# A change to a kernel

A Trainium2 kernel in raw Bass. Each change is traced through the code before it is run; then its result is given, and at the end why.

## The inputs

From the reference program:

~~~python
kernel_name = 'mk_macaron_d1_jaxref_r8_b2c473'
_drawn_inputs = setup_inputs
def setup_inputs(seed: int=0):
    np.random.seed(seed)
    _w = jnp.asarray
    def _L0_attn_setup():
        import jax, jax.numpy as jnp
        import numpy as np
        HIDDEN = 512
        HEAD_DIM = 128
        N_Q_HEADS = 32
        N_KV_HEADS = 8
        SLIDING_WINDOW = 128
        ROPE_THETA = 10000.0
        BATCH, SEQ = (1, 256)
        def _rope(t, pos):
            d = t.shape[-1]
            half = d // 2
            inv_freq = ROPE_THETA ** (-jnp.arange(half, dtype=jnp.float32) / half)
            ang = pos[:, None].astype(jnp.float32) * inv_freq[None, :]
            cos = jnp.cos(ang)[None, :, None, :]
            sin = jnp.sin(ang)[None, :, None, :]
            t1, t2 = (t[..., :half], t[..., half:])
            return jnp.concatenate([t1 * cos - t2 * sin, t1 * sin + t2 * cos], axis=-1)
        key = jax.random.key(seed)
        ks = jax.random.split(key, 5)
        w_scale = HIDDEN ** (-0.5)
        return {'x': jax.random.normal(ks[0], (BATCH, SEQ, HIDDEN), jnp.float32), 'wq': jax.random.normal(ks[1], (HIDDEN, N_Q_HEADS * HEAD_DIM), jnp.float32) * w_scale, 'wk': jax.random.normal(ks[2], (HIDDEN, N_KV_HEADS * HEAD_DIM), jnp.float32) * w_scale, 'wv': jax.random.normal(ks[3], (HIDDEN, N_KV_HEADS * HEAD_DIM), jnp.float32) * w_scale, 'wo': jax.random.normal(ks[4], (N_Q_HEADS * HEAD_DIM, HIDDEN), jnp.float32) * w_scale}
    _L0_attn_in = _L0_attn_setup()
    def _L0_ffn_setup():
        import jax, jax.numpy as jnp
        import numpy as np
        B, S, D, O, E, R = (2, 512, 512, 512, 8, 16)
        TOP_K = 2
        SCALING = 32.0 / 16.0
        key = jax.random.key(seed)
        k = jax.random.split(key, 6)
        x = jax.random.normal(k[0], (B, S, D), dtype=jnp.float32)
        W_base = jax.random.normal(k[1], (O, D), dtype=jnp.float32) * 0.02
        b_base = jax.random.normal(k[2], (O,), dtype=jnp.float32) * 0.02
        W_router = jax.random.normal(k[3], (E, D), dtype=jnp.float32) * 0.01
        lora_A = jax.random.normal(k[4], (E, R, D), dtype=jnp.float32) * (1.0 / np.sqrt(D))
        lora_B = jax.random.normal(k[5], (E, O, R), dtype=jnp.float32) * 0.02
        return {'x': x, 'W_base': W_base, 'b_base': b_base, 'W_router': W_router, 'lora_A': lora_A, 'lora_B': lora_B}
    _L0_ffn_in = _L0_ffn_setup()
    _d = {'L0_attn_x': _L0_attn_in['x'], 'L0_attn_wq': _L0_attn_in['wq'], 'L0_attn_wk': _L0_attn_in['wk'], 'L0_attn_wv': _L0_attn_in['wv'], 'L0_attn_wo': _L0_attn_in['wo'], 'L0_ffn_W_base': _L0_ffn_in['W_base'], 'L0_ffn_b_base': _L0_ffn_in['b_base'], 'L0_ffn_W_router': _L0_ffn_in['W_router'], 'L0_ffn_lora_A': _L0_ffn_in['lora_A'], 'L0_ffn_lora_B': _L0_ffn_in['lora_B']}
    _x0 = _d['L0_attn_x']
    _d['L0_attn_x'] = jax.random.normal(jax.random.fold_in(jax.random.key(seed), 1), (4, 256, 512), dtype=_x0.dtype)
    del _x0
    return _d
def setup_inputs(seed=0):
    import zlib
    import numpy as np
    out = dict(_drawn_inputs(seed))
    spreads = {}
    factors = {}
    for name, (base, spread) in spreads.items():
        noise = np.random.default_rng([zlib.crc32(name.encode()), seed]).standard_normal(out[name].shape)
        drawn = base * np.exp(spread * noise) if base else spread * noise
        out[name] = jnp.asarray(drawn.astype(out[name].dtype))
    for name, factor in factors.items():
        out[name] = (out[name] * factor).astype(out[name].dtype)
    return out
~~~

## The kernel

This version passes the check below. Parts that the changes do not touch are left out, as marked.

~~~python
from contextlib import ExitStack
import numpy as np
import concourse.bass as bass
import concourse.mybir as mybir
from concourse.alu_op_type import AluOpType as ALU
F32 = mybir.dt.float32
F32R = mybir.dt.float32r
I32 = mybir.dt.int32
ACT = mybir.ActivationFunctionType
P = 128
BATCH, SEQ, HID = 4, 256, 512
TOK = BATCH * SEQ
NT = TOK // P
KT = HID // P
HEADS, KV, DH = 32, 8, 128
G = HEADS // KV
WINDOW = 128
EXPERTS, RANK, OUT = 8, 16, 512
# ... lines 19 to 36 left out
    before = sum(LAST_HALVES[0]) if last and hf else 0
# ... lines 38 to 49 left out
assert WINDOW == P and SEQ == 2 * P and OUT == HID and G * DH == HID
# ... lines 51 to 65 left out
def macaron(nc, x_in, wq, wk, wv, wo, w_base, b_base, w_router, lora_a, lora_b, ident_in, mask_in, side_in, rope_in, out):
    ctx = ExitStack()
    with ctx:
        def sb(name, shape, dt=F32):
            return ctx.enter_context(nc.sbuf_tensor(name, shape, dt))
        def sem(name):
            return ctx.enter_context(nc.semaphore(name))
        x = sb("x", [P, NT, HID])
        xnT = [sb(f"xnT_{s}", [P, KT, TOK], F32R) for s in ("hi", "lo")]
# ... lines 75 to 82 stand in the diff
        raw = sb("raw", [P, RING, HID])
        wq_s = [sb(f"wq_{s}", [P, KT, G * DH], F32R) for s in ("hi", "lo")]
        wk_s = [sb(f"wk_{s}", [P, KT, DH], F32R) for s in ("hi", "lo")]
        wv_s = [sb(f"wv_{s}", [P, KT, DH], F32R) for s in ("hi", "lo")]
        wo_s = [sb(f"wo_{s}", [P, G, HID], F32R) for s in ("hi", "lo")]
        q = [sb(f"q_{s}", [P, 2, G, HALF], F32R) for s in ("hi", "lo")]
# ... lines 89 to 95 left out
        pT_both = sb("pT_hi_lo", [P, 2, 3, G, P], F32R)
        pT = [pT_both[:, s, :, :, :] for s in range(2)]
        oT = [sb(f"oT_{s}", [P, 2, 2, G, P], F32R) for s in ("hi", "lo")]
# ... lines 99 to 113 left out
        ebuf = sb("ebuf", [P, 2, 2, 16])
        etop = sb("etop", [P, 2, 8])
        two = sb("two", [P, 2, 8])
        rest = sb("rest", [P, 2, 16])
        esum = sb("esum", [P, 2])
        einv = sb("einv", [P, 2])
# ... lines 120 to 125 stand in the diff
        A, S, T, O, C = bank[0:2], bank[2:4], bank[4], bank[5:7], bank[7]
        OUTB = [[[bank[4], bank[5]], [bank[6], bank[7]]], [[bank[0], bank[1]], [bank[6], bank[7]]]]
# ... lines 128 to 134 stand in the diff
            if ln == 1 and t >= 6 or ln == 2 and t >= 2:
                return bank[4 + t % 2]
            return A[t % 2]
        def xn_buf(ln, t):
            if ln == 1:
                return (prob, sm)[t % 2][:, :, P:3 * P]
            return swap[:, t % 2, :].rearrange("p (a n) -> p a n", a=2)
        ident_landed, tables_landed = sem("ident_landed"), sem("tables_landed")
        x_landed = [sem(f"x_landed{i}") for i in range(NT // 2)]
        w_landed = [sem(f"ffn_w_landed{i}") for i in range(4)]
        la_landed, lbr_landed, b_landed = sem("lora_a_landed"), sem("lora_b_landed"), sem("bias_landed")
        preset, warm_ready = sem("preset"), sem("warm_up_ready")
        prep_tr, prep_hi, prep_lo = sem("prep_transposed"), sem("prep_hi"), sem("prep_lo")
        kept, refetched = sem("wb_kept"), sem("wb_refetched")
# ... lines 149 to 155 stand in the diff
        out_done, x_out = sem("ffn_out_done"), sem("ffn_x_done")
        stored = sem("stored")
        raw_landed = [sem(f"raw_landed{i}") for i in range(RING)]
        conv_hi, conv_lo = sem("w_hi_done"), sem("w_lo_done")
        a_done, a_free = sem("proj_done"), sem("proj_bank_read")
        vcopy_done, vdiff_done, vt_done = sem("vT_copied"), sem("vT_diff"), sem("v_transposed")
        swap_done, t2_done, sum_done = sem("swap_done"), sem("sin_done"), sem("rope_sum_done")
        qhi_done, qlo_done, vhi_done = sem("qk_hi"), sem("qk_lo"), sem("v_hi")
        part_done = sem("part_scores_done")
        s_done, min_done, exp_done = sem("scores_done"), sem("min_done"), sem("exp_done")
        rinv_done, norm_done = sem("rinv_done"), sem("norm_done")
        parted, mask_turn = sem("pT_parted"), sem("mask_turn")
        t_done, pthi_done, ptlo_done = sem("pT_done"), sem("pT_hi"), sem("pT_lo")
        pv_done, othi_done, otlo_done = sem("pv_done"), sem("oT_hi"), sem("oT_lo")
        c_done, x_added = sem("wo_done"), sem("attn_x_done")
        def wait(eng, s, n):
            if not isinstance(n, int) or n > 0:
                eng.wait_ge(s, n)
# ... lines 174 to 191 left out
        def rstd_steps(engine, then, t0, t1):
            vr, y, a, b = var[:, t0:t1], rstd[:, t0:t1], nt1[:, t0:t1], nt2[:, t0:t1]
            then(engine.tensor_scalar(vr, mv[:, t0:t1, 1], EPS, None, ALU.add))
            then(engine.tensor_scalar(y.bitcast(I32), vr.bitcast(I32), -0.5, RSQRT_MAGIC, ALU.mult, ALU.add))
            for _ in range(NEWTON):
                then(engine.tensor_tensor(a, y, y, ALU.mult))
                if engine is nc.vector:
                    then(engine.scalar_tensor_tensor(b, a, -0.5, vr, ALU.mult, ALU.mult))
                    then(engine.scalar_tensor_tensor(y, b, 1.5, y, ALU.add, ALU.mult))
                else:
                    then(engine.tensor_tensor(b, a, vr, ALU.mult))
                    then(engine.tensor_scalar(b, b, -0.5, 1.5, ALU.mult, ALU.add))
# ... lines 204 to 206 left out
        def _(sp):
# ... lines 208 to 214 left out
            lbv = rot[:, 0, :].rearrange("p (c e r) -> p c e r", c=OUT // P, e=EXPERTS)
            for c in range(OUT // P):
# ... lines 217 to 226 left out
            def group(g, last):
# ... lines 228 to 230 left out
                for kind, i in order:
# ... lines 232 to 234 left out
                    elif kind == "o":
                        sp.wait_ge(conv_lo, wq_lo(g, i))
                        off, src = i, wo[bass.ds(g * (G * DH) + i * DH, DH), :]
                    elif kind == "q":
# ... lines 239 to 244 left out
            sp.wait_ge(prep_tr, 6)
# ... lines 246 to 254 left out
            with sp.Fori(1, KV - 1) as g:
                group(g, False)
            group(KV - 1, True)
            sp.wait_ge(kept, 32)
            sp.wait_ge(s_done, SLOTS * (2 * KV - 1))
# ... lines 260 to 262 left out
            for t in range(NT):
                sp.wait_ge(x_out, NT + t + 1)
# ... lines 265 to 267 left out
        def _(pool):
            nc.gpsimd.memset(bias_rows[0:33, :].bitcast(F32), 0.0).then_inc(preset, 1)
            nc.gpsimd.memset(one_rows[0:33, :].bitcast(F32), 0.0).then_inc(preset, 1)
            pool.wait_ge(preset, 2)
            for r in (0, 32):
                nc.gpsimd.memset(one_rows[r:r + 1, :].bitcast(F32), 1.0).then_inc(preset, 1)
            pool.wait_ge(preset, 4)
# ... lines 275 to 280 stand in the diff
                                        ALU.subtract).then_inc(bias_lo, 1)
                pool.wait_ge(bias_lo, 1)
            steps = [0]
            def then(ins):
                steps[0] += 1
                ins.then_inc(pool_step, 1)
                pool.wait_ge(pool_step, steps[0])
            def norm_rstd(ln, t0, t1):
                pool.wait_ge(aggr, NT * ln + t1)
                then(nc.gpsimd.tensor_scalar(shift[:, t0:t1], mv[:, t0:t1, 0], -1.0, None, ALU.mult))
                rstd_steps(nc.gpsimd, then, t0, t1)
                nc.gpsimd.tensor_tensor(shift[:, t0:t1], shift[:, t0:t1], rstd[:, t0:t1], ALU.mult).then_inc(rstd_done, 1)
# ... lines 293 to 304 left out
            def p_part(u, s):
# ... lines 306 to 308 left out
                nc.gpsimd.affine_select(pT_both[:, :, 2, h, :], pT_both[:, :, 1, h, :].bitcast(F32),
                                        pattern=[[0, 2], [1, P]], compare_op=ALU.is_ge, fill=zero,
                                        base=0, channel_multiplier=-1).then_inc(parted, 1)
            def rope_lo(j, m, par):
                r = 5 * j + m
                hi = k[0][:, par, :] if m == 0 else q[0][:, par, m - 1, :]
                lo = k[1][:, par, :] if m == 0 else q[1][:, par, m - 1, :]
                pool.wait_ge(qhi_done, r + 1)
                nc.gpsimd.tensor_tensor(lo, rot[:, m % 2, :], hi.bitcast(F32), ALU.subtract).then_inc(qlo_done, 1)
            def weights(g, hf, s, last):
                if hf == 0 and s == 4:
                    for i in range(G):
                        split_lo(wo_pos(g, i), (6 + i) % RING, wo_s[0][:, i, :], wo_s[1][:, i, :])
# ... lines 322 to 327 left out
                    split_lo(wv_pos(g + 1), (6 + 9) % RING, wv_s[0][:, :, :], wv_s[1][:, :, :])
            def group(g, first, last):
                for hf in range(2):
                    for s in range(SLOTS):
                        split, m = (ended(first, last, hf, c) for c in (s - 1, s))
                        if m is not None and m < 5:
# ... lines 334 to 339 stand in the diff
                            rope_lo(target(g, last, hf), split, 1 if last else 1 - hf)
                        weights(g, hf, s, last)
            norm_rstd(0, 2, 4)
            split_bias()
            norm_rstd(0, 4, NT)
            split_lo(0, 0, wk_s[0][:, :, :], wk_s[1][:, :, :])
            norm_rstd(1, 0, 2)
            for i in range(KT - 1):
                split_lo(1 + i, (1 + i) % RING, wq_s[0][:, i, :], wq_s[1][:, i, :])
            norm_rstd(1, 2, 4)
            split_lo(KT, KT % RING, wq_s[0][:, KT - 1, :], wq_s[1][:, KT - 1, :])
            norm_rstd(1, 4, 6)
# ... lines 352 to 354 left out
                    rope_sin(0, m)
                if m:
                    rope_lo(0, m - 1, 0)
            group(0, True, False)
            with pool.Fori(1, KV - 1) as g:
# ... lines 360 to 365 stand in the diff
            for c in range(OUT // P):
                act.dma_start(raw[:, c, :], wbv[:, c, :]).then_inc(w_landed[c], 16)
            for r in range(2):
                act.dma_start(b_stage[r], b_base.rearrange("(a n) -> a n", a=1)).then_inc(b_landed, 16)
            def prepare_router():
                act.wait_ge(prep_tr, 1)
                nc.scalar.activation(ar[0][:, :, 0:ER], bank[2][:, :].rearrange("p (t n) -> p t n", t=KT),
                                     ACT.Copy).then_inc(prep_hi, 1)
                act.wait_ge(prep_tr, 2)
                nc.scalar.activation(ar[0][:, :, ER:ARW], bank[3][:, 0:KT * EXPERTS].rearrange("p (t n) -> p t n", t=KT),
                                     ACT.Copy).then_inc(prep_hi, 1)
            def prepare_dense(lo, hi):
                for d in range(lo, hi):
                    act.wait_ge(prep_tr, 3 + d)
                    nc.scalar.activation(wb[0][:, d, :], bank[4 + d][:, :], ACT.Copy).then_inc(prep_hi, 1)
            def prepare_lora_b():
                act.wait_ge(prep_tr, 7)
                nc.scalar.activation(lb[0][:, :], bank[6][:, :], ACT.Copy).then_inc(prep_hi, 1)
                act.wait_ge(b_landed, 32)
# ... lines 385 to 390 stand in the diff
                nc.scalar.activation(xnT[0][:, :, t * P:(t + 1) * P],
                                     xt_bank(ln, t)[:, :].rearrange("p (c n) -> p c n", c=KT), ACT.Copy).then_inc(xhi_done, 1)
            def xn(ln, t):
                i = NT * ln + t
                wait(act, tr_done, i - 1)
                nc.scalar.activation(xn_buf(ln, t), x[:, t, :].rearrange("p (a n) -> p a n", a=2), ACT.Identity,
                                     bias=shift[:, t:t + 1], scale=rstd[:, t:t + 1]).then_inc(xn_done, 1)
            def ht_hi(f, pr):
                p = 4 * f + pr
                act.wait_ge(ht_done, p + 1)
                wait(act, out_done, NT * f + 2 * (pr - 1))
                nc.scalar.activation(oT[0][:, pr % 2, 0, 0:2, :], ht_bank(f, pr)[:, 0:2 * P].rearrange("p (i n) -> p i n", i=2),
                                     ACT.Copy).then_inc(hthi_done, 1)
            def router_copy(f, pr):
                p = 4 * f + pr
                act.wait_ge(ar_done, p + 1)
                for i in range(2):
                    last = nc.scalar.activation(ar_part[:, i, :], S[i][:, ARW:2 * ARW], ACT.Copy)
# ... lines 409 to 415 left out
            def split_hi(n, slot, count, dst):
# ... lines 417 to 420 left out
                nc.scalar.activation(dst, src, ACT.Copy).then_inc(conv_hi, 1)
            def weights(g, hf, s, last, part):
                def count(off):
                    return 2 * g + (6 + off) // RING + 1
                if hf == 0 and s == 4:
                    for i in part:
                        wait(act, c_done, 8 * g)
                        split_hi(wo_pos(g, i), (6 + i) % RING, count(i), wo_s[0][:, i, :])
# ... lines 429 to 438 left out
            def rope_swap(j, m):
                r = 5 * j + m
                act.wait_ge(a_done, 6 * j + m + 1)
                wait(act, sum_done, {0: r, 1: r - 2}.get(m, r - 1))
                half = DH // 2
                for a, b in ((0, half), (half, 0)):
                    last = nc.scalar.activation(swap[a:a + half, m % 2, :], A[m % 2][b:b + half, :], ACT.Copy)
                    last.then_inc(swap_done, 1) if a else None
            def rope_hi(j, m, par):
                r = 5 * j + m
                hi = k[0][:, par, :] if m == 0 else q[0][:, par, m - 1, :]
                act.wait_ge(sum_done, r + 1)
                wait(act, s_done, SLOTS * (j - 1))
                nc.scalar.activation(hi, rot[:, m % 2, :], ACT.Copy).then_inc(qhi_done, 1)
            def v_copy(j):
                act.wait_ge(a_done, 6 * j + 6)
                act.wait_ge(sum_done, 5 * j + 4)
                nc.scalar.activation(v_half(swap[:, 1, :], 0), v_half(A[1][:, :], 0), ACT.Copy).then_inc(vcopy_done, 1)
            def v_hi(j, par):
                act.wait_ge(vt_done, j + 1)
                wait(act, pv_done, 4 * (j - 1))
                nc.scalar.activation(v[0][:, par, :, :], A[1][:, :].rearrange("p (t n) -> p t n", t=HT),
                                     ACT.Copy).then_inc(vhi_done, 1)
            def softmax_exp(u, s):
                act.wait_ge(min_done, u + 1)
                for i, (lo, hi) in enumerate(((0, P), (P, 2 * P))):
                    src = S[s % 2][:, 2 * P:3 * P] if i else sm[:, s % 2, 0:P]
                    last = nc.scalar.activation(S[s % 2][:, lo:hi], src, ACT.Exp,
                                                bias=nmax[:, s % 2, i:i + 1], scale=-1.0,
                                                accum_out=rsum[:, s % 2, i:i + 1])
                last.then_inc(exp_done, 1)
            def p_hi(u, s, beta):
                act.wait_ge(t_done, u + 1)
                wait(act, pv_done, 2 * beta)
                nc.scalar.activation(pT[0][:, 0:2, s % G, :], T[:, 0:2 * P].rearrange("p (c n) -> p c n", c=2),
                                     ACT.Copy).then_inc(pthi_done, 1)
            def o_hi(beta, par):
                for i in range(2):
                    act.wait_ge(pv_done, 2 * beta + i + 1)
                    wait(act, c_done, 2 * (beta - 1))
                    nc.scalar.activation(oT[0][:, par, i, :, :], O[i][:, :].rearrange("p (h n) -> p h n", h=G),
                                         ACT.Copy).then_inc(othi_done, 1)
            def group(g, first, last):
                for hf in range(2):
                    for s in range(SLOTS):
                        u, beta, b = 16 * g + 8 * hf + s, 4 * g + 2 * hf + s // G, s // G
# ... lines 485 to 492 left out
                        elif m is not None:
                            rope_swap(target(g, last, hf), m)
                        if not (start and s == 0):
                            p_hi(u - 1, s - 1, beta - (s % G == 0))
                        if last and hf == 1 and s == 2:
                            act.wait_ge(sum_done, 5 * 2 * KV)
                            act.wait_ge(vt_done, 2 * KV)
                            act.wait_ge(rstd_done, 6)
# ... lines 501 to 505 left out
                        if last and hf == 1 and s == 7:
                            act.wait_ge(rstd_done, 7)
                            xn(2, 2)
                            xn(2, 3)
                        if s % G == 1 and not (start and b == 0):
                            o_hi(beta - 1, (b + 1) % 2)
                        if split is not None and split < 5:
# ... lines 513 to 522 left out
            act.wait_ge(rstd_done, 1)
            act.wait_ge(xn_done, 2)
            xn(0, 2)
            router_exp(0, 0)
            xn(0, 3)
            x_hi(0, 2)
            x_hi(0, 3)
            prepare_lora_b()
            ht_hi(0, 0)
            router_copy(0, 1)
            router_exp(0, 1)
            act.wait_ge(rstd_done, 2)
            xn(0, 4)
            xn(0, 5)
            split_hi(0, 0, 1, wk_s[0][:, :, :])
            x_hi(0, 4)
            x_hi(0, 5)
            ht_hi(0, 1)
            router_copy(0, 2)
            xn(0, 6)
# ... lines 543 to 548 left out
            ht_hi(0, 2)
            act.wait_ge(rstd_done, 3)
# ... lines 551 to 557 left out
            act.wait_ge(rstd_done, 4)
            xn(1, 2)
            xn(1, 3)
            ht_hi(0, NT // 2 - 1)
            x_hi(1, 2)
            x_hi(1, 3)
            act.wait_ge(rstd_done, 5)
# ... lines 565 to 570 left out
            act.wait_ge(shift_done, 1)
            xn(1, 6)
            xn(1, 7)
            rope_swap(0, 1)
            rope_hi(0, 0, 0)
            rope_swap(0, 2)
            rope_hi(0, 1, 0)
            x_hi(1, 6)
            x_hi(1, 7)
            rope_swap(0, 3)
            rope_hi(0, 2, 0)
            rope_swap(0, 4)
            rope_hi(0, 3, 0)
            v_copy(0)
            rope_hi(0, 4, 0)
            group(0, True, False)
            with act.Fori(1, KV - 1) as g:
                group(g, False, False)
            group(KV - 1, False, True)
            p_hi(16 * KV - 1, SLOTS - 1, 4 * KV - 1)
            o_hi(4 * KV - 1, 1)
            router_copy(1, 0)
            router_exp(1, 0)
# ... lines 594 to 604 stand in the diff
                    x_hi(2, 2 * pr + 2)
                    x_hi(2, 2 * pr + 3)
            ht_hi(1, NT // 2 - 1)
        @block.vector
        def _(dve):
            steps = [0]
# ... lines 611 to 614 left out
            def norm_stats(ln, t):
                if ln == 0 and t % 2 == 0:
                    dve.wait_ge(x_landed[t // 2], 16)
                elif ln == 1:
                    dve.wait_ge(x_out, t + 1)
                elif ln == 2:
                    dve.wait_ge(x_added, 8 * (KV - 1) + t + 1)
                then(nc.vector.bn_stats(stats[:, t, :], x[:, t, :]))
                nc.vector.bn_aggr(mv[:, t, :], stats[:, t, :]).then_inc(aggr, 1)
            def norm_rstd(ln, t0, t1):
                dve.wait_ge(aggr, NT * ln + t1)
                rstd_steps(nc.vector, then, t0, t1)
                if ln:
                    nc.vector.scalar_tensor_tensor(shift[:, t0:t1], mv[:, t0:t1, 0], -1.0, rstd[:, t0:t1],
                                                   ALU.mult, ALU.mult).then_inc(shift_done, 1)
            def norm(ln, t0, t1):
                for t in range(t0, t1):
                    norm_stats(ln, t)
                norm_rstd(ln, t0, t1)
            def xn(ln, t):
                nc.vector.tensor_scalar(xn_buf(ln, t), x[:, t, :].rearrange("p (a n) -> p a n", a=2), mv[:, t, 0:1], rstd[:, t:t + 1],
                                        ALU.subtract, ALU.mult).then_inc(xn_done, 1)
# ... lines 637 to 642 left out
            def router(f, pr):
# ... lines 644 to 646 left out
                for i in range(2):
                    last = nc.vector.tensor_tensor(logits[:, i, :], S[i][:, ER:ARW], ar_part[:, i, ER:ARW], ALU.add)
# ... lines 649 to 654 left out
                wait(dve, ht_done, p)
                for i in range(2):
                    nc.vector.tensor_tensor(sm[:, i, 0:ER], S[i][:, 0:ER], ar_part[:, i, 0:ER], ALU.add)
# ... lines 658 to 663 left out
                nc.vector.tensor_tensor(esum[:, :], etop[:, :, 0], etop[:, :, 1], ALU.add)
# ... lines 665 to 677 left out
                last.then_inc(hw_done, 1)
            def ht_lo(f, pr):
                p = 4 * f + pr
                dve.wait_ge(hthi_done, p + 1)
                nc.vector.tensor_tensor(oT[1][:, pr % 2, 0, 0:2, :], ht_bank(f, pr)[:, 0:2 * P].rearrange("p (i n) -> p i n", i=2),
                                        oT[0][:, pr % 2, 0, 0:2, :].bitcast(F32), ALU.subtract).then_inc(htlo_done, 1)
            def ffn_out(f, pr):
# ... lines 685 to 690 stand in the diff
                dve.wait_ge(prep_hi, 1)
                nc.vector.tensor_tensor(ar[1][:, :, 0:ER], bank[2][:, :].rearrange("p (t n) -> p t n", t=KT),
                                        ar[0][:, :, 0:ER].bitcast(F32), ALU.subtract).then_inc(prep_lo, 1)
                dve.wait_ge(prep_hi, 2)
                nc.vector.tensor_tensor(ar[1][:, :, ER:ARW], bank[3][:, 0:KT * EXPERTS].rearrange("p (t n) -> p t n", t=KT),
                                        ar[0][:, :, ER:ARW].bitcast(F32), ALU.subtract).then_inc(prep_lo, 1)
            def prepare_dense():
                for d in range(KT):
                    dve.wait_ge(prep_hi, 3 + d)
                    nc.vector.tensor_tensor(wb[1][:, d, :], bank[4 + d][:, :], wb[0][:, d, :].bitcast(F32),
                                            ALU.subtract).then_inc(prep_lo, 1)
            def prepare_lora_b():
                dve.wait_ge(prep_hi, 7)
                nc.vector.tensor_tensor(lb[1][:, :], bank[6][:, :], lb[0][:, :].bitcast(F32),
                                        ALU.subtract).then_inc(prep_lo, 1)
            def rope_cos(j, m):
                r = 5 * j + m
                dve.wait_ge(swap_done, r + 1)
                wait(dve, qlo_done, {0: r, 1: r - 2}.get(m, r - 1))
# ... lines 710 to 713 left out
            def rope_sum(j, m):
# ... lines 715 to 717 left out
                nc.vector.tensor_tensor(rot[:, m % 2, :], rot[:, m % 2, :], swap[:, m % 2, :],
                                        ALU.add).then_inc(sum_done, 1)
# ... lines 720 to 723 left out
            def v_lo(j, par):
                dve.wait_ge(vhi_done, j + 1)
                nc.vector.tensor_tensor(v[1][:, par, :, :], A[1][:, :].rearrange("p (t n) -> p t n", t=HT),
                                        v[0][:, par, :, :].bitcast(F32), ALU.subtract).then_inc(a_free, 1)
            def softmax_min(u, s):
                dve.wait_ge(s_done, u + 1)
                wait(dve, exp_done, u - 1)
                sc = S[s % 2]
                nc.vector.tensor_tensor(sm[:, s % 2, 0:P], sc[:, P:2 * P], mask[:, 0:P], ALU.add).then_inc(part_done, 1)
# ... lines 733 to 735 left out
                nc.vector.tensor_tensor_reduce(sm[:, s % 2, 0:P], sc[:, 0:P], sm[:, s % 2, 0:P], 1.0, FMAX,
                                               ALU.add, ALU.min, nmax[:, s % 2, 0:1])
                nc.vector.tensor_reduce(nmax[:, s % 2, 1:2], sc[:, 2 * P:3 * P],
                                        axis=mybir.AxisListType.X, op=ALU.min).then_inc(min_done, 1)
            def softmax_norm(u, s):
# ... lines 741 to 743 left out
                wait(dve, t_done, u - 1)
# ... lines 745 to 751 left out
                                        pT[0][:, 0:2, s % G, :].bitcast(F32), ALU.subtract).then_inc(ptlo_done, 1)
            def o_lo(beta, par):
                for i in range(2):
                    dve.wait_ge(othi_done, 2 * beta + i + 1)
                    nc.vector.tensor_tensor(oT[1][:, par, i, :, :], O[i][:, :].rearrange("p (h n) -> p h n", h=G),
                                            oT[0][:, par, i, :, :].bitcast(F32), ALU.subtract).then_inc(otlo_done, 1)
# ... lines 758 to 764 stand in the diff
                    norm_stats(2, s // 2 + 1)
                if s == 3:
                    x_lo(2, 0)
                    x_lo(2, 1)
            def group(g, first, last):
                for hf in range(2):
                    for s in range(SLOTS):
                        u, beta, b = 16 * g + 8 * hf + s, 4 * g + 2 * hf + s // G, 2 * hf + s // G
# ... lines 773 to 776 left out
                        if s % G == 3 and not start:
                            x_add(beta - 1, (b - 1) % BATCH, 0)
                        if s % G == 0 and not (first and b < 2):
                            x_add(beta - 2, (b - 2) % BATCH, 1)
                        softmax_norm(u, s)
                        if split is not None and split < 5:
                            rope_sum(target(g, last, hf), split)
                        if m is not None and m < 5:
# ... lines 785 to 793 left out
                        if s % G == 1 and not start:
                            o_lo(beta - 1, (b + 1) % 2)
# ... lines 796 to 802 left out
            norm_stats(0, 2)
            norm_stats(0, 3)
# ... lines 805 to 811 left out
            norm_stats(0, 4)
            norm_stats(0, 5)
            ht_lo(0, 0)
            norm_stats(0, 6)
            norm_stats(0, 7)
            for pr in range(1, NT // 2):
                router(0, pr)
                ffn_out(0, pr - 1)
                norm_stats(1, 2 * pr - 2)
# ... lines 821 to 823 left out
                if pr == NT // 2 - 1:
                    norm_stats(1, 2 * pr - 1)
                ht_lo(0, pr)
                if pr < NT // 2 - 1:
                    norm_stats(1, 2 * pr - 1)
# ... lines 829 to 831 left out
            norm_stats(1, NT - 2)
            norm_stats(1, NT - 1)
            norm_rstd(1, 6, NT)
# ... lines 835 to 849 left out
            rope_sum(0, 4)
            softmax_min(0, 0)
            group(0, True, False)
            with dve.Fori(1, KV - 1) as g:
                group(g, False, False)
# ... lines 855 to 876 stand in the diff
                ffn_out(1, pr - 1)
            ht_lo(1, NT // 2 - 1)
            ffn_out(1, NT // 2 - 1)
        @block.tensor
        def _(pe):
            mm, tp = nc.tensor.matmul, nc.tensor.transpose
            def prepare():
                pe.wait_ge(warm_ready, 1)
                for _ in range(WARM):
                    mm(bank[7][:, 0:3 * P], sm[:, 0, 0:P], sm[:, 0, :], start=True, stop=True)
                pe.wait_ge(ident_landed, 16)
                pe.wait_ge(la_landed, 32)
                for d in range(KT):
                    last = tp(bank[2][:, d * P:(d + 1) * P], raw[:, 4, d * P:(d + 1) * P], ident[:, :])
                last.then_inc(prep_tr, 1)
                for d in range(KT):
                    last = tp(bank[3][:, d * EXPERTS:(d + 1) * EXPERTS], rot[0:EXPERTS, 1, d * P:(d + 1) * P],
                              ident[0:EXPERTS, 0:EXPERTS])
                last.then_inc(prep_tr, 1)
                for c in range(OUT // P):
                    pe.wait_ge(w_landed[c], 16)
                    for d in range(KT):
                        last = tp(bank[4 + d][:, c * P:(c + 1) * P], raw[:, c, d * P:(d + 1) * P], ident[:, :])
                        if c == OUT // P - 1:
                            last.then_inc(prep_tr, 1)
            def prepare_lora_b():
                pe.wait_ge(lbr_landed, 16 * (OUT // P))
# ... lines 904 to 909 stand in the diff
                wait(pe, xlo_done, i - 1)
                for c in range(KT):
                    last = tp(xt_bank(ln, t)[:, c * P:(c + 1) * P], xn_buf(ln, t)[:, c // 2, c % 2 * P:(c % 2 + 1) * P], ident[:, :])
                last.then_inc(tr_done, 1)
            def lora_router(f, pr):
                for i in range(2):
                    c = slice((2 * pr + i) * P, (2 * pr + i + 1) * P)
                    pe.wait_ge(xhi_done, NT * 2 * f + 2 * pr + i + 1)
                    if f == 1 and pr == 0:
                        pe.wait_ge(norm_done, 16 * KV - 1 + i)
                    for d in range(KT):
                        mm(S[i][:, 0:2 * ARW], xnT[0][:, d, c], ar_both[:, d, :, :], start=(d == 0), stop=False)
                for i in range(2):
                    c = slice((2 * pr + i) * P, (2 * pr + i + 1) * P)
                    pe.wait_ge(xlo_done, NT * 2 * f + 2 * pr + i + 1)
                    for d in range(KT):
                        last = mm(S[i][:, 0:ARW], xnT[1][:, d, c], ar[0][:, d, :], start=False, stop=(d == KT - 1))
                last.then_inc(ar_done, 1)
            def dense(f, pr, lo=0, hi=24):
                for step_ in range(lo, hi):
                    i, n, d = step_ // 12, step_ % 12 // KT, step_ % KT
                    if step_ == 0 and pr >= 2:
                        pe.wait_ge(x_out, NT * f + 2 * pr - 2)
                    a, b = PASSES[n]
                    mm(OUTB[f][pr % 2][i][:, :], xnT[a][:, d, (2 * pr + i) * P:(2 * pr + i + 1) * P], wb[b][:, d, :],
                       start=(n == 0 and d == 0), stop=False)
# ... lines 936 to 952 stand in the diff
                        last = mm(OUTB[f][pr % 2][i][:, :], oT[a][:, pr % 2, 0, i, :], lb[b][:, :],
                                  start=False, stop=(n == 2))
                    last.then_inc(out_done, 1)
            def project(j, hf, lo, hi, g):
                for n in range(lo, hi):
                    m, i = n // 12, n % 12
                    if i == 0:
                        wait(pe, a_free, 6 * j + m - 1)
# ... lines 961 to 967 left out
                    last = mm(A[m % 2][:, :], w, xnT[b][:, d, hf * HALF:(hf + 1) * HALF],
# ... lines 969 to 976 left out
            def scores(u, s, j, hf):
                b, h = s // G, s % G
                pe.wait_ge(qlo_done, 5 * j + 2 + h)
                wait(pe, norm_done, u - 1)
                q0, q1 = (slice(b * SEQ + i * P, b * SEQ + (i + 1) * P) for i in range(2))
                mm(S[s % 2][:, 0:2 * P], q[0][:, hf, h, q0], k_both[:, :, hf, q0], start=True, stop=False)
                mm(S[s % 2][:, 0:P], q[1][:, hf, h, q0], k[0][:, hf, q0], start=False, stop=True)
                for n, (a, c) in enumerate(PASSES):
                    last = mm(S[s % 2][:, 2 * P:4 * P], q[a][:, hf, h, q1], k[c][:, hf, b * SEQ:(b + 1) * SEQ],
                              start=(n == 0), stop=(n == 2))
                last.then_inc(s_done, 1)
            def p_transpose(u, s):
                pe.wait_ge(norm_done, u + 1)
                wait(pe, ptlo_done, u)
# ... lines 991 to 993 left out
            def values(beta, par, b, j):
                pe.wait_ge(a_free, 6 * j + 6)
                pe.wait_ge(ptlo_done, 4 * beta + 4)
                wait(pe, otlo_done, 2 * beta)
                for i, blocks in enumerate((((0, 0),), ((1, 0), (2, 1)))):
                    todo = [(blk, kb, a, c) for blk, kb in blocks for a, c in PASSES]
                    for n, (blk, kb, a, c) in enumerate(todo):
                        if n == len(PASSES):
                            pe.wait_ge(parted, 4 * beta + 4)
                        last = mm(O[i][:, :], v[a][:, par, 2 * b + kb, :], pT[c][:, blk, :, :],
                                  start=(n == 0), stop=(n == len(todo) - 1))
                    last.then_inc(pv_done, 1)
# ... lines 1006 to 1019 stand in the diff
                for hf in range(2):
                    j = 2 * g + hf
                    for s in range(SLOTS):
                        u, beta, b = 16 * g + 8 * hf + s, 4 * g + 2 * hf + s // G, 2 * hf + s // G
                        start = first and b == 0
                        if s == v_slot(last, hf) and not start:
                            v_transpose(j)
                        if start and s == 0:
                            pe.wait_ge(xlo_done, 2 * NT)
                        pos = spread(first, last, hf)
                        project(target(g, last, hf), 1 if last else 1 - hf, pos[s], pos[s + 1], g if last else g + hf)
                        if last and hf == 1 and s >= 4:
                            if s == 4:
                                pe.wait_ge(refetched, 32)
                                pe.wait_ge(xlo_done, 2 * NT + 2)
                            dense(1, 0, 6 * (s - 4), 6 * (s - 3))
                        if s == 0 and start:
                            v_transpose(j)
                        prev_hf = ((b - 1) % BATCH) // 2
                        if s < SLOTS - 1:
                            scores(u + 1, s + 1, j, hf)
                        elif not (last and hf == 1):
# ... lines 1042 to 1044 left out
                        if last and hf == 1 and s == 3:
                            pe.wait_ge(a_free, 6 * 2 * KV)
                            x_transpose(2, 0)
                            x_transpose(2, 1)
                        if s % G == 1 and not start:
                            values(beta - 1, prev_hf, (b - 1) % 2, j - (s < G))
                        if s % G >= 2 and not start:
                            out_project(beta - 1, (b - 1) % 2, s % G - 2, g if b else g - 1)
# ... lines 1053 to 1058 left out
            pe.wait_ge(prep_hi, 6)
            dense(0, 0, 0, KT)
            pe.wait_ge(prep_lo, 6)
            dense(0, 0, KT, 12)
            x_transpose(0, 2)
            x_transpose(0, 3)
            prepare_lora_b()
            dense(0, 0, 12, 24)
            h_transpose(0, 0)
# ... lines 1068 to 1073 stand in the diff
                if pr < NT // 2 - 1:
                    dense(0, pr, 0, 20)
                    x_transpose(0, 2 * pr + 2)
                    x_transpose(0, 2 * pr + 3)
                    dense(0, pr, 20, 24)
                else:
# ... lines 1080 to 1086 left out
            lora_out(0, NT // 2 - 1)
            pe.wait_ge(xlo_done, NT + NT // 2)
            project(0, 0, 0, 12, 0)
            x_transpose(1, 4)
            x_transpose(1, 5)
            project(0, 0, 12, 36, 0)
            pe.wait_ge(x_out, 6)
            x_transpose(1, 6)
            x_transpose(1, 7)
            project(0, 0, 36, 72, 0)
            scores(0, 0, 0, 0)
            group(0, True, False)
            with pe.Fori(1, KV - 1) as g:
                group(g, False, False)
            group(KV - 1, False, True)
            p_transpose(16 * KV - 1, SLOTS - 1)
            lora_router(1, 0)
            values(4 * KV - 1, 1, 1, 2 * KV - 1)
            out_project(4 * KV - 1, 1, 0, KV - 1)
# ... lines 1106 to 1118 stand in the diff
                dense(1, pr, 0, before)
                if pr < NT // 2 - 1:
                    x_transpose(2, 2 * pr + 2)
                    x_transpose(2, 2 * pr + 3)
                dense(1, pr, before, 16 if pr == NT // 2 - 1 else 24)
                h_transpose(1, pr)
                if pr == NT // 2 - 1:
                    dense(1, pr, 16, 24)
            lora_out(1, NT // 2 - 1)
_INS = ["L0_attn_x", "L0_attn_wq", "L0_attn_wk", "L0_attn_wv", "L0_attn_wo", "L0_ffn_W_base", "L0_ffn_b_base",
        "L0_ffn_W_router", "L0_ffn_lora_A", "L0_ffn_lora_B"]
def kernel(**inputs):
# ... lines 1131 to 1140 left out
    args.append(nc.dram_tensor("out", (BATCH, SEQ, HID), F32, kind="ExternalOutput").ap())
# ... lines 1142 to 1144 left out
~~~

## The check

Each version is built for the chip and then run in the instruction-level simulator with its race detector on. The run must end, and the outputs must be finite and agree with the reference within bounds. A version can fail by a data race, a semaphore race, a deadlock, NaN or inf, wrong values, a read of memory that it has not written, or a refusal by the build. The simulator fills memory that was never written with NaN and refuses most reads of bytes that still belong to an earlier tile. The race detector takes semaphore waits and drains, with what follows from them, as order. Queue order serves between TensorE's matmuls and transposes, except in the row-tile case below; on another engine it does not order a compute instruction's write after an earlier compute instruction's read, whatever the distance. It also counts as data races, when nothing orders them, two engines on one PSUM bank and 32-partition quadrant, reads included; two matmuls from different row tiles of one tiling mode into one bank and quadrant; and two Pool instructions in which different Q7 cores both read or both write the same 16 partitions, the cores being counted from each operand's start partition. A wait on an engine's compute instruction covers its earlier compute instructions. Most reads of SBUF or PSUM bytes last written under another tensor's name are refused, padding included.

## Change 1, to the kernel above

~~~diff
--- before.py
+++ after.py
@@ -75,8 +75,7 @@
         ident = sb("ident", [P, P])
         mask = sb("mask", [P, 3 * P])
         rope = sb("rope", [P, 4, SEQ])
-        bias_rows = sb("bias_hi_lo", [P, OUT], F32R)
-        one_rows = sb("one_rows", [P, P], F32R)
+        half_bias = sb("half_bias", [P, OUT])
         ar_both = sb("ar_hi_lo", [P, KT, 2, ARW], F32R)
         ar = [ar_both[:, :, s, :] for s in range(2)]
         lb = [sb(f"lb_{s}", [P, OUT], F32R) for s in ("hi", "lo")]
@@ -120,6 +119,8 @@
         wgt = sb("wgt", [P, 2, 8])
         ones_b = prob[:, :, :].rearrange("p a c -> p (a c)")
         b_stage = [ones_b[r:r + 1, 0:OUT] for r in (0, 32)]
+        bias_rows = pT_both[:, 0, 0, :, :].rearrange("p h n -> p (h n)")
+        one_rows = pT_both[:, 1, 0, 0, :]
         wb = [q[s][:, 0, :, :] for s in range(2)]
         wb_keep = [nc.dram_tensor(f"wb_keep_{s}", [P, KT, OUT], F32, kind="Internal").ap() for s in ("hi", "lo")]
         bank = [ctx.enter_context(nc.psum_tensor(f"bank{i}", [P, 512], F32)) for i in range(8)]
@@ -128,7 +129,11 @@
         def ht_bank(f, pr):
             if f == 0:
                 return bank[2] if pr == NT // 2 - 1 else bank[0]
-            return bank[4] if pr else bank[3]
+            return bank[4] if pr else bank[7]
+        def wo_bank(beta, i):
+            if isinstance(beta, int) and beta == 4 * KV - 1 and i == 1:
+                return O[1]
+            return C
         def xt_bank(ln, t):
             if ln == 1 and 4 <= t < 6:
                 return S[t % 2]
@@ -149,7 +154,7 @@
         step, aggr = sem("dve_step"), sem("mean_var_done")
         pool_step, rstd_done, shift_done = sem("pool_step"), sem("pool_rstd_done"), sem("dve_rstd_done")
         xn_done, tr_done, xhi_done, xlo_done = sem("xn_done"), sem("xT_done"), sem("xT_hi"), sem("xT_lo")
-        bias_hi, bias_lo = sem("bias_hi"), sem("bias_lo")
+        biased, bias_hi, bias_lo = sem("bias_added"), sem("bias_hi"), sem("bias_lo")
         ar_copied = sem("ar_part_copied")
         ar_done, esub_done, e_done, hw_done = sem("ar_done"), sem("esub_done"), sem("e_done"), sem("hw_done")
         ht_done, hthi_done, htlo_done = sem("hT_done"), sem("hT_hi"), sem("hT_lo")
@@ -275,6 +280,9 @@
             nc.gpsimd.memset(ebuf[:, :, :, :], -1.0).then_inc(preset, 1)
             nc.gpsimd.memset(two[:, :, :], -1.0).then_inc(preset, 1)
             zero = nc.gpsimd.to_reg(0.0)
+            def bias(t):
+                pool.wait_ge(xn_done, NT * 2 + t + 1)
+                nc.gpsimd.tensor_tensor(x[:, t, :], x[:, t, :], half_bias[:, :], ALU.add).then_inc(biased, 1)
             def split_bias():
                 pool.wait_ge(bias_hi, 2)
                 nc.gpsimd.tensor_tensor(bias_rows[32:33, :], b_stage[1], bias_rows[32:33, :].bitcast(F32),
@@ -334,6 +342,8 @@
                             rope_sin(target(g, last, hf), m)
                         if last and hf == 1 and s in (1, 5):
                             norm_rstd(2, s // 2, s // 2 + 2)
+                        if last and hf == 1 and s in (4, 6):
+                            bias(s // 2 - 2)
                         if not (first and hf == 0 and s == 0):
                             p_part(16 * g + 8 * hf + s - 1, s - 1)
                         if split is not None and split < 5:
@@ -360,6 +370,13 @@
                 group(g, False, False)
             group(KV - 1, False, True)
             p_part(16 * KV - 1, SLOTS - 1)
+            bias(2)
+            bias(3)
+            norm_rstd(2, 4, 6)
+            for pr in (2, 3):
+                pool.wait_ge(hw_done, 3 + pr)
+                bias(2 * pr)
+                bias(2 * pr + 1)
         @block.scalar
         def _(act):
             wbv = w_base.rearrange("(c p) d -> p c d", p=P)
@@ -385,6 +402,9 @@
                 act.wait_ge(preset, 4)
                 for r in range(2):
                     nc.scalar.activation(bias_rows[32 * r:32 * r + 1, :], b_stage[r], ACT.Copy).then_inc(bias_hi, 1)
+            def spread_bias():
+                act.wait_ge(prep_tr, 8)
+                nc.scalar.activation(half_bias[:, :], bank[7][:, :], ACT.Copy, scale=0.5).then_inc(prep_hi, 1)
             def x_hi(ln, t):
                 i = NT * ln + t
                 act.wait_ge(tr_done, i + 1)
@@ -531,6 +551,7 @@
             ht_hi(0, 0)
             router_copy(0, 1)
             router_exp(0, 1)
+            spread_bias()
             act.wait_ge(rstd_done, 2)
             xn(0, 4)
             xn(0, 5)
@@ -594,11 +615,11 @@
             x_hi(2, 2)
             x_hi(2, 3)
             for pr in range(1, NT // 2):
-                ht_hi(1, pr - 1)
                 if pr < NT // 2 - 1:
-                    act.wait_ge(shift_done, 2)
+                    act.wait_ge(*((rstd_done, 8) if pr == 1 else (shift_done, 2)))
                     xn(2, 2 * pr + 2)
                     xn(2, 2 * pr + 3)
+                ht_hi(1, pr - 1)
                 router_copy(1, pr)
                 router_exp(1, pr)
                 if pr < NT // 2 - 1:
@@ -685,6 +706,8 @@
                 for i in range(2):
                     t = 2 * pr + i
                     dve.wait_ge(out_done, NT * f + t + 1)
+                    if f == 1:
+                        dve.wait_ge(biased, t + 1)
                     nc.vector.scalar_tensor_tensor(x[:, t, :], OUTB[f][pr % 2][i][:, :], 0.5, x[:, t, :],
                                                    ALU.mult, ALU.add).then_inc(x_out, 1)
             def prepare_router():
@@ -758,7 +781,7 @@
             def x_add(beta, b, i):
                 dve.wait_ge(c_done, 2 * beta + i + 1)
                 wait(dve, x_added, 2 * beta + i)
-                nc.vector.tensor_tensor(x[:, 2 * b + i, :], C[:, :], x[:, 2 * b + i, :], ALU.add).then_inc(x_added, 1)
+                nc.vector.tensor_tensor(x[:, 2 * b + i, :], wo_bank(beta, i)[:, :], x[:, 2 * b + i, :], ALU.add).then_inc(x_added, 1)
             def ffn_start(s):
                 if s in (0, 4):
                     norm_stats(2, s // 2)
@@ -855,22 +878,23 @@
             group(KV - 1, False, True)
             x_add(4 * KV - 2, BATCH - 2, 1)
             p_lo(16 * KV - 1, SLOTS - 1)
+            norm_stats(2, 4)
+            norm_stats(2, 5)
             o_lo(4 * KV - 1, 1)
             router(1, 0)
             x_add(4 * KV - 1, BATCH - 1, 0)
-            norm_stats(2, 4)
-            norm_stats(2, 5)
             x_lo(2, 2)
             x_lo(2, 3)
+            x_add(4 * KV - 1, BATCH - 1, 1)
             ht_lo(1, 0)
-            x_add(4 * KV - 1, BATCH - 1, 1)
             norm_stats(2, 6)
             norm_stats(2, 7)
-            norm_rstd(2, 4, NT)
             for pr in range(1, NT // 2):
                 if pr > 1:
                     ht_lo(1, pr - 1)
                 router(1, pr)
+                if pr == 1:
+                    norm_rstd(2, 6, NT)
                 if pr < NT // 2 - 1:
                     x_lo(2, 2 * pr + 2)
                     x_lo(2, 2 * pr + 3)
@@ -904,6 +928,10 @@
                 for c in range(OUT // P):
                     last = tp(bank[6][:, c * P:(c + 1) * P], rot[:, 0, c * P:(c + 1) * P], ident[:, :])
                 last.then_inc(prep_tr, 1)
+            def spread_bias():
+                pe.wait_ge(bias_hi, 2)
+                pe.wait_ge(bias_lo, 1)
+                mm(bank[7][:, :], one_rows[0:33, :], bias_rows[0:33, :], start=True, stop=True).then_inc(prep_tr, 1)
             def x_transpose(ln, t):
                 i = NT * ln + t
                 pe.wait_ge(xn_done, i + 1)
@@ -936,17 +964,19 @@
             def h_transpose(f, pr):
                 p = 4 * f + pr
                 pe.wait_ge(hw_done, p + 1)
-                if ht_bank(f, pr) in (bank[0], bank[4]):
+                if f == 1 and pr == 0:
+                    pe.wait_ge(x_added, 8 * KV - 1)
+                elif ht_bank(f, pr) in (bank[0], bank[4]):
                     pe.wait_ge(xlo_done, NT * 2 * f + min(2 * pr + 3, NT))
                 for i in range(2):
                     last = tp(ht_bank(f, pr)[:, i * P:(i + 1) * P], sm[:, i, 0:ER], ident[:, :])
                 last.then_inc(ht_done, 1)
             def lora_out(f, pr):
-                if f == 0 and pr == 0:
-                    pe.wait_ge(bias_hi, 1)
-                    pe.wait_ge(bias_lo, 1)
-                for i in range(2):
-                    mm(OUTB[f][pr % 2][i][:, :], one_rows[0:33, :], bias_rows[0:33, :], start=False, stop=False)
+                if f == 0:
+                    if pr == 1:
+                        pe.wait_ge(prep_hi, 8)
+                    for i in range(2):
+                        mm(OUTB[f][pr % 2][i][:, :], one_rows[0:33, :], bias_rows[0:33, :], start=False, stop=False)
                 pe.wait_ge(htlo_done, 4 * f + pr + 1)
                 for i in range(2):
                     for n, (a, b) in enumerate(PASSES):
@@ -1006,14 +1036,17 @@
             def out_project(beta, par, i, g):
                 pe.wait_ge(conv_hi, wo_pos(g, G - 1) + 1)
                 pe.wait_ge(othi_done, 2 * beta + i + 1)
-                wait(pe, x_added, 2 * beta + i)
+                if wo_bank(beta, i) is C:
+                    wait(pe, x_added, 2 * beta + i)
+                else:
+                    pe.wait_ge(otlo_done, 2 * beta + 2)
                 for n, (a, c) in enumerate(((0, 0), (0, 1), (1, 0))):
                     if c:
                         pe.wait_ge(conv_lo, wo_lo(g, G - 1))
                     if a:
                         pe.wait_ge(otlo_done, 2 * beta + i + 1)
                     for h in range(G):
-                        last = mm(C[:, :], oT[a][:, par, i, h, :], wo_s[c][:, h, :],
+                        last = mm(wo_bank(beta, i)[:, :], oT[a][:, par, i, h, :], wo_s[c][:, h, :],
                                   start=(h == 0 and n == 0), stop=(h == G - 1 and n == 2))
                 last.then_inc(c_done, 1)
             def group(g, first, last):
@@ -1068,6 +1101,7 @@
             for pr in range(1, NT // 2):
                 lora_router(0, pr)
                 if pr == 1:
+                    spread_bias()
                     pe.wait_ge(prep_lo, 7)
                     pe.wait_ge(prep_hi, 7)
                 lora_out(0, pr - 1)
@@ -1106,13 +1140,11 @@
             pe.wait_ge(ptlo_done, 16 * KV)
             x_transpose(2, 2)
             x_transpose(2, 3)
+            out_project(4 * KV - 1, 1, 1, KV - 1)
             h_transpose(1, 0)
-            out_project(4 * KV - 1, 1, 1, KV - 1)
-            lora_out(1, 0)
             for pr in range(1, NT // 2):
                 lora_router(1, pr)
-                if pr > 1:
-                    lora_out(1, pr - 1)
+                lora_out(1, pr - 1)
                 before = 16 if pr == 1 else 0
                 if pr == 1:
                     pe.wait_ge(x_added, 8 * KV)
~~~

### Trace

1. The hunks, in order.
 - a: `bias_rows`, `one_rows` lose their own tensors; `half_bias` [P, OUT] F32 is added.
 - b: both names become views of `pT_both` (hi block 0, and lo block 0 head 0).
 - c: `ht_bank(1,0)` moves from bank 3 to bank 7; `wo_bank` sends the last half of the last beta to `O[1]` = bank 6.
 - d: semaphore `biased`.
 - e, f, g: Pool `bias(t)`, called at s=4, 6 of the last half and after the loop, plus `norm_rstd(2,4,6)`.
 - h, i: ACT `spread_bias` from bank 7 into `half_bias`, incrementing `prep_hi`.
 - j: ACT order in the tail; the wait becomes `rstd_done` 8 for pr 1.
 - k: `ffn_out` waits on `biased`.
 - l, m: `x_add` reads `wo_bank`; the DVE tail is reordered and `norm_rstd(2,6,NT)` moves after router(1,1).
 - n: PE `spread_bias`.
 - o: waits of `h_transpose`, `lora_out`.
 - p, q, r: `out_project` waits, the call, and the tail order.

2. Views first. `pT_both` is [P, 2, 3, G, P], so `pT_both[:,0,0,:,:]` is [P, 512], which matches OUT, and `pT_both[:,1,0,0,:]` is [P, 128]. Both are F32R, as before. Pool writes rows 0:33 by memset, then ones in rows 0 and 32; ACT and Pool write the bias rows. All of these go through `pT_both`, so the name is the same. The ranges are disjoint: hi block 0 and lo block 0.

3. When does attention overwrite them? `p_hi(0,0)` writes `pT[0][:,0:2,0,:]` after `t_done` 1, a PE increment in group 0. The last reader of the rows is `lora_out(0,3)` on PE, which is issued before `project(0,0,...)` and group. A wait on an engine's compute instruction covers its earlier compute instructions, so `t_done` orders ACT's write after those matmuls. DVE `p_lo` waits on something following `pthi_done` or `t_done`; its lines are partly out, but it subtracts pT[0], so it needs `pthi_done`. `p_part` writes block 2 only. Closed.

4. Is block 0 of `pT_both` read by `affine_select` or others before? The first use is after p_hi. `one_rows` memset is on `pT_both[0:33,1,0,0,:]`, with the same `preset` count: 2 + 2 = 4. Closed.

5. PE `spread_bias` comes after `lora_router(0,1)`. It waits `bias_hi` 2 and `bias_lo` 1, then writes bank 7 whole, start=True. Who uses bank 7 then? `OUTB[0][1][1]` is bank 7, and `dense(0,1)` follows later in the same pr=1 body. `prepare_dense` had bank 4+3 = 7; its readers were ACT (`prep_hi` 6) and DVE (`prep_lo` 6), which PE waited for before `dense(0,0,KT,12)`. Warm-up matmuls are earlier on PE. The write is closed.

6. ACT reads bank 7 after `prep_tr` 8. Count: `prepare` gives 1+1+4 = 6, and `prepare_lora_b` gives 7. The new matmul makes 8. No other increment exists; SP's wait of 6 stands. The next write of bank 7 is `dense(0,1)` with i=1, steps 12 to 24, in the pr=1 body. It has no new wait, but `lora_out(0,0)` precedes it? In the pr=1 body the order is `lora_router`, `spread_bias`, `lora_out(0,0)`, then `dense(0,1,0,20)`. `lora_out(0,0)` has no wait on `prep_hi` 8, because that wait is at pr == 1. What does it wait for? `htlo_done` 1. DVE `ht_lo(0,0)` follows `hthi_done` 1, which ACT `ht_hi(0,0)` gives before `spread_bias`. So that does not order it. But the call for pr-1 = 0 has pr=0 inside. `dense(0,1)` step 12 starts on bank 7 with start=True.

7. Does some other wait cover it? ACT order: `ht_hi(0,0)`, `router_copy(0,1)`, `router_exp(0,1)`, `spread_bias`, xn(0,4), xn(0,5), `split_hi`, `x_hi(0,4)`. On PE in pr=1: `dense(0,1,0,20)` precedes `x_transpose(0,4)`, whose `xn_done` 5 wait comes only after step 19. `dense` itself waits on `x_out` only for pr >= 2. Steps 12 to 19 write bank 7 (OUTB[0][1][1]). Is OUTB[0][1] really [bank6, bank7]? `OUTB = [[[bank[4], bank[5]], [bank[6], bank[7]]], ...]`: yes. The lines between `lora_out(0, pr - 1)` and `if pr < NT // 2 - 1:` are unprinted only if the hunk omits them; the diff's context ends on `lora_out(0, pr - 1)`, at new line 1107, and the listing's next line is the `if pr`, contiguous with it. So no extra wait is there.

8. Could `prep_hi` 7 help? PE waits `prep_hi` 7 after `spread_bias`; that is `prepare_lora_b` in ACT, before the read of bank 7. `prep_lo` 7 is the same. Neither covers increment 8. The new wait `prep_hi` 8 sits in `lora_out(0,1)`, which runs in the pr=2 body, after `dense(0,1)` has written bank 7.

9. Is the race real in time? PE issues `lora_out(0,0)`: two bias matmuls, then a wait on `htlo_done` 1, six matmuls, then 12 dense steps on bank 6, then bank 7. ACT must, after the matmul, wait `prep_tr` 8 and copy. The read's start is not held up by PE, but ACT first does `router_copy(0,1)` (after `ar_done` 2, early) and `router_exp(0,1)`, which waits on DVE. DVE's router softmax can lag, so the read may even come after the overwrite. Whichever way, nothing orders the read before the write, and between these two engines the detector takes only waits and drains, with what follows from them, as order.

10. Is there an indirect route? PE waits between `spread_bias` and step 12 are `prep_lo` 7, `prep_hi` 7 and `htlo_done` 1. The DVE instruction behind `htlo_done` 1, `ht_lo(0,0)`, precedes router(0,1). None follows ACT's bank 7 read. The hazard is not closed.

11. Remaining places. `ht_bank(1,0)` = bank 7 = C: `h_transpose` waits `x_added` 8*KV-1 = 63, the reader of the last C write. Dense on [bank6, bank7] for f=1, pr=1 comes after `x_added` 64; `dense(1,1)` on bank 7 after `ht_lo(1,0)` is covered by `htlo_done` in `lora_out(1,0)`. `out_project(…,1)` writes bank 6 after `otlo_done` 2*31+2 = 64, all O[1] reads. Closed.

12. Pool `bias(t)` for t=4,5 needs `xn_done` 21 and 22 and `hw_done` 5; it adds to `x` after the xn read. ACT's `rstd_done` count: 7 existed, and `norm_rstd(2,4,6)` makes 8. Pool reaches it after bias(2), bias(3), which wait `xn_done` 20, given by ACT at s=7; no cycle shows. `half_bias` is read by Pool after `xn_done`, later on ACT than its write. Closed.

13. Weighing: one unordered pair stands out, ACT's read of bank 7 in `spread_bias` against PE's `dense(0,1)` step 12. The Trainium skill's PSUM page names two engines on one bank and quadrant as a collision. The access is on every run's path, so the forecast is a reported data race; wrong bias values would only follow it.

Verdict before the run: it fails with a data race (chance of passing: 7 in 100).

### Result

The version failed with a data race.

~~~text
PsumBankConflict: PSUM bank conflict (core 0): Activation READ(bank7) and the earlier PE WRITE(bank7) both use PSUM bank 7, partitions 0-31, and nothing orders them: the earlier instruction is PE instruction #133 and engine Activation is only synchronized with PE instructions through #110.
Prior Instruction I-3880 :  PE Matmult out=[dt.float32@bank7_set:[[512, 128], [1, 512]]] in=[dt.float32r@q_hi_set+1024:[[4096, 128], [1, 512]], dt.float32r@xnT_hi_set+2432:[[4096, 128], [1, 128]]] start_tensor_calc=False stop_tensor_calc=False tile_size=(128, 128) tile_position=(0, 0) 
Current Instruction I-984 : ACT Activation wait:S[prep_transposed]>=8 out=[dt.float32@half_bias_set:[[512, 128], [1, 512]]] in=[dt.float32@bank7_set:[[512, 128], [1, 512]], 0, 0.5, 0] func=ActivationFunctionType.Copy  update:S[prep_hi]++1
~~~

## Trying a fix

Steps 6 to 10 of the trace already found this fault: ACT's bank 7 read in `spread_bias` (I-984, `prep_transposed` >= 8, writing `half_bias`) has no order with PE matmul #133 (I-3880, reading `q_hi` and `xnT_hi`) of `dense(0, 1)`; ACT is synchronized only through #110. The repair must put the `prep_hi` 8 wait, placed too late in `lora_out(0, 1)`, before step 12.

~~~diff
--- before.py
+++ after.py
@@ -974,6 +974,4 @@
             def lora_out(f, pr):
                 if f == 0:
-                    if pr == 1:
-                        pe.wait_ge(prep_hi, 8)
                     for i in range(2):
                         mm(OUTB[f][pr % 2][i][:, :], one_rows[0:33, :], bias_rows[0:33, :], start=False, stop=False)
@@ -1107,5 +1105,8 @@
                 lora_out(0, pr - 1)
                 if pr < NT // 2 - 1:
-                    dense(0, pr, 0, 20)
+                    dense(0, pr, 0, 12)
+                    if pr == 1:
+                        pe.wait_ge(prep_hi, 8)
+                    dense(0, pr, 12, 20)
                     x_transpose(0, 2 * pr + 2)
                     x_transpose(0, 2 * pr + 3)
~~~

Steps 12 to 19 of `dense(0, 1)`, the first later writes of bank 7, now follow ACT's eighth `prep_hi` increment. A deadlock is unlikely: `x_transpose(0, 4)` already needed `xn_done` 5, which ACT gives after `spread_bias`, and the dense steps now held back signal nothing. No count changes. What remains is a second fault hidden behind this one, most likely in the reordered tail, whose printed waits recount cleanly. Chance of passing: 88 in 100.

The patched version passed the check.

The run confirms that the eighth `prep_hi` increment, awaited before step 12 of `dense(0, 1)`, orders ACT's copy before PE reuses bank 7; it does not show what the patched version does on a chip, where it was not run. This cures the fault and keeps the whole change. It gives up the overlap of steps 12 to 19 with ACT's work up to that copy. Deleting the wait in `lora_out` loses nothing, since the moved one stands earlier on PE.

## Why change 1 failed

The rule, two engines on one bank and quadrant unordered, is in the check and the Trainium skill's PSUM page. Before the change no engine copied a bias out of bank 7: PE added the bias rows straight into the output banks, and the earlier readers of bank 7 were covered by the waits on `prep_hi` and `prep_lo` 6. A chip can be harmed: a collision corrupts reads, and a late copy takes dense partial sums (not run).

The trace in hindsight. The forecast was right, by the real cause. Steps 6 to 8 decided it. Step 9's remark that the read may follow the overwrite is what the message shows, since PE's write is the earlier instruction. Step 3's account of `p_lo`, its "`p_part` writes block 2 only" and step 9's claim that `router_exp` waits on DVE rested partly on left-out lines. The patched version keeps the `pT_both` views, the bank 6 and bank 7 changes of the tail and the Pool order of steps 2 to 4, 11 and 12, and the check raises nothing there.

To carry over. When a change parks a new result in a PSUM bank for another engine to copy out, find the producer's next write to that bank and check that a wait which covers the copy stands before it, not one loop body later. The copy's own increment serves, and so does that of a later compute instruction of the copying engine or a wait on anything ordered after the copy.
